# A change to a kernel

A Trainium2 kernel in raw Bass. Each change is traced through the code before it is run; then its result is given, and at the end why.

## The reference

~~~python
import numpy as np
import jax
import jax.numpy as jnp
def _softmax(x, axis=-1):
    return jax.nn.softmax(x, axis=axis)
def _gelu(x):
    return jax.nn.gelu(x, approximate=True)
def _silu(x):
    return jax.nn.silu(x)
def _sigmoid(x):
    return jax.nn.sigmoid(x)
def _layernorm(x, axis=-1, eps=1e-05):
    m = jnp.mean(x, axis=axis, keepdims=True)
    v = jnp.var(x, axis=axis, keepdims=True)
    return (x - m) / jnp.sqrt(v + eps)
def _scatter_add(tgt, idx, src, axis=0):
    return tgt.at[idx].add(src)
def _segment_sum(src, seg, n):
    return jax.ops.segment_sum(src, seg, n)
kernel_name = 'mk_adj_preln_d1_adj_r2_48ab88'
def setup_inputs(seed: int=0):
    np.random.seed(seed)
    _w = jnp.asarray
    def _rec_inputs():
        import jax
        import jax.numpy as jnp
        _gk = jax.random.key(seed)
        x = -0.0005207 + 1.001 * jax.random.normal(jax.random.fold_in(_gk, 1), (8192, 128), jnp.float32)
        _w = (1.0 + jnp.arange(8192, dtype=jnp.float32)) ** (-0.5)
        _w = _w / _w.mean()
        _pij = jnp.clip(0.00195312 * _w[:, None] * _w[None, :], 0.0, 1.0)
        _a = jax.random.uniform(jax.random.fold_in(_gk, 2), (8192, 8192)) < _pij
        adj = _a.astype(jnp.int32)
        return (x, adj)
    x, adj = _rec_inputs()
    def _L0_gnn_setup():
        import jax, jax.numpy as jnp
        import numpy as np
        ALPHA = 0.2
        NEG_INF = -9000000000000000.0
        key = jax.random.key(seed)
        k1, k2, k3, k4 = jax.random.split(key, 4)
        N, F_in, F_out = (4096, 128, 128)
        x = jax.random.normal(k1, (N, F_in), dtype=jnp.float32)
        adj = jax.random.randint(k2, (N, N), 0, 2, dtype=jnp.int32)
        W = jax.random.normal(k3, (F_in, F_out), dtype=jnp.float32) * (1.0 / np.sqrt(F_in))
        a = jax.random.normal(k4, (2 * F_out, 1), dtype=jnp.float32) * 0.05
        return {'x': x, 'adj': adj, 'W': W, 'a': a}
    _L0_gnn_all = _L0_gnn_setup()
    _L0_gnn_in = {k: v for k, v in _L0_gnn_all.items() if k in ('W', 'a')}
    del _L0_gnn_all
    return {'x': x, 'adj': adj, 'L0_gnn_W': _L0_gnn_in['W'], 'L0_gnn_a': _L0_gnn_in['a']}
def reference(x, adj, L0_gnn_W, L0_gnn_a):
    import jax
    import jax.numpy as jnp
    def _L0_gnn_ref(x, adj, W, a):
        import jax, jax.numpy as jnp
        import numpy as np
        ALPHA = 0.2
        NEG_INF = -9000000000000000.0
        h = x @ W
        F_out = h.shape[1]
        a1 = a[:F_out, 0]
        a2 = a[F_out:, 0]
        s1 = h @ a1
        s2 = h @ a2
        e = jax.nn.leaky_relu(s1[:, None] + s2[None, :], negative_slope=ALPHA)
        scores = jnp.where(adj > 0, e, NEG_INF)
        attention = jax.nn.softmax(scores, axis=1)
        h_prime = attention @ h
        return jax.nn.elu(h_prime)
    h = jnp.maximum(_layernorm(x, axis=-1), 0.0)
    x = x + _L0_gnn_ref(h, adj, L0_gnn_W, L0_gnn_a)
    return x
_drawn_inputs = setup_inputs
def setup_inputs(seed=0):
    import zlib
    import numpy as np
    out = dict(_drawn_inputs(seed))
    spreads = {}
    factors = {}
    for name, (base, spread) in spreads.items():
        noise = np.random.default_rng([zlib.crc32(name.encode()), seed]).standard_normal(out[name].shape)
        drawn = base * np.exp(spread * noise) if base else spread * noise
        out[name] = jnp.asarray(drawn.astype(out[name].dtype))
    for name, factor in factors.items():
        out[name] = (out[name] * factor).astype(out[name].dtype)
    return out
~~~

## The kernel

This version passes the check below. Parts that the changes do not touch are left out, as marked.

~~~python
import concourse.bass as bass
from concourse import mybir
from contextlib import ExitStack
dt = mybir.dt
ALU = mybir.AluOpType
ACT = mybir.ActivationFunctionType
AX = mybir.AxisListType
RMAX = bass.bass_isa.ReduceOp.max
ALPHA = 0.2
EPS = 1e-5
PLUS, MINUS = 0x20, 0x10
NOEDGE = PLUS | MINUS
PLUS4, MINUS4 = PLUS * 0x01010101, MINUS * 0x01010101
MINUS_RESCALE = 4.0
FP16_TOP = 32768.0
def build(nc, x, adj, W, a, out):
    N, F = x.shape
    P = 128
    NB = N // P
    NQ = 4
    QC = N // NQ
    NH = 2
    CC = QC // NH
    NS = 4
    NT = CC // 128
    NK = 4
    NJ = NH * NT * NK
    NI = NB // 2
    CH = 2 * NH
    R = F + 1
    CW = CC // 4
    G = NJ // NK
    XP = 4
    GP = G // XP
# ... lines 35 to 40 left out
    with ctx:
        def sb(name, shape, d):
            return ctx.enter_context(nc.sbuf_tensor(name, shape, d))
        def bank(name):
            return ctx.enter_context(nc.psum_tensor(name, [P, 512], f32))
        def sem(name):
            return ctx.enter_context(nc.semaphore(name))
# ... lines 48 to 53 left out
        s2row = sb("s2row", [P, QC], f32)
        s1bias = sb("s1bias", [P, NB, NS], f32)
        a_plus = sb("a_plus", [P, NB], f32)
# ... lines 57 to 59 left out
        mean_h = sb("mean_h", [P, F], f32)
# ... lines 61 to 78 left out
        small = sb("small", [P, 12], f32)
        hn_t_high = sb("hn_t_high", [P, G // 2, NK * P], f32)
        bexp = sb("bexp", [P, 2, NJ], f32)
        bscaled = sb("bscaled", [P, 2, NJ], f32)
# ... lines 83 to 89 left out
        low_start = 3 * NJ // 4 * 4 * R
        hn_t_low = uv_flat[:, low_start:low_start + N].bitcast(f32).rearrange("p (m n) -> p m n", n=NK * P)
        hn_t = [hn_t_low[:, m, :] for m in range(G // 2)] + [hn_t_high[:, m, :] for m in range(G // 2)]
        uv32 = hn[:, :, :, :].rearrange("p (i w) k f -> p i w k f", w=2)
# ... lines 94 to 109 left out
        misc_ps = acc_minus[1]
        mean_ps = acc_minus[1][:, 0:F]
        x_landed = [sem(f"x_landed{i}") for i in range(XP)]
        w_landed = sem("w_landed")
        adj_landed = [sem(f"adj_landed{q}") for q in range(CH)]
# ... lines 115 to 130 left out
        s1_spread_mm = sem("s1_spread_mm")
        s1bias_ready = sem("s1bias_ready")
        s1col_ready = sem("s1col_ready")
        minus_one = sem("minus_one")
        s2_mm = sem("s2_mm")
        s2_copied = sem("s2_copied")
        s2_step = sem("s2_step")
        s2max_ready = sem("s2max_ready")
        bexp_ready = sem("bexp_ready")
        aexp_ready = sem("aexp_ready")
        mean_step = sem("mean_step")
        mean_mm = sem("mean_mm")
        rstd_ready = sem("rstd_ready")
        s2_part = sem("s2_part")
        bscaled_ready = sem("bscaled_ready")
        den_ready = sem("den_ready")
        h_mm = sem("h_mm")
        uv32_ready = sem("uv32_ready")
        high_ready = sem("high_ready")
        low_pool = sem("low_pool")
        low_dve = sem("low_dve")
        noedge_dve = sem("noedge_dve")
        noedge_act = sem("noedge_act")
        signs_ready = sem("signs_ready")
        code_ready = sem("code_ready")
        code_turned = sem("code_turned")
        masks_ready = sem("masks_ready")
        chunk_summed = sem("chunk_summed")
        pair_factors = sem("pair_factors")
# ... lines 160 to 167 left out
        FINISH_STEPS = 10
        S_ACT = 1
        S_DVE = NS - S_ACT
        block = ctx.enter_context(nc.Block())
        def parity(n, q):
            return q % 2 if isinstance(n, int) and n == 0 else q // NH
        def half(n, q):
            return q // 2 if isinstance(n, int) and n == 0 else q % NH
        def load_adj(eng, n, q, quarters):
            for g in quarters:
                eng.dma_start(raw_slot[q][32 * g:32 * g + 32, :, :],
                              adj_view[g, half(n, q), :, 2 * n + parity(n, q), :, :]).then_inc(adj_landed[q], 16)
        def load_x(eng, i, quarters):
            for g in quarters:
                eng.dma_start(x_sb[:, GP * i:GP * (i + 1), g, :], x_quarters[g, :, GP * i:GP * (i + 1), :])\
                    .then_inc(x_landed[i], 16)
        def by_set(group):
            return group.rearrange("f (k g b) -> f k g b", k=NK, g=NQ)
        def by_node(bank_):
            return bank_[:, :].rearrange("f (g b k) -> f k g b", g=NQ, k=NK)
        def by_quarter(row, i):
            return row.rearrange("p (g t) -> p g t", g=NQ)[:, :, NK * XP * i:NK * XP * (i + 1)]
        def lows_pool(gr):
            return gr + 1 + (gr + 1) // 2
        def lows_dve(gr):
            return gr // 2 + 1
        def low_part(eng, gr, w):
            lo = uv[:, NK * gr:NK * gr + NK, 2 * R * w + R:2 * R * w + R + F]
            hi = uv[:, NK * gr:NK * gr + NK, 2 * R * w:2 * R * w + F]
            return eng.tensor_tensor(lo, uv32[:, gr % 2, w, :, :], hi, ALU.subtract)
        @block.sync
        def _(sp):
            sp.dma_start(w_sb[:, :], W).then_inc(w_landed, 16)
            for i in range(2):
                sp.dma_start(a_sb[:, i:i + 1], a[i * F:(i + 1) * F, :]).then_inc(w_landed, 16)
            for i in range(XP):
                load_x(sp, i, range(NQ))
            for q in range(CH):
                load_adj(sp, 0, q, range(NQ))
            def load_iteration(n):
                for q in range(CH):
                    sp.wait_ge(noedge_dve, CH * n + q - CH + 1)
                    sp.wait_ge(noedge_act, CH * n + q - CH + 1)
                    load_adj(sp, n, q, (0, 1))
# ... lines 212 to 228 left out
        def _(pool):
# ... lines 230 to 237 left out
            for i in range(XP):
                gr = GP * i + GP - 1
                part = slice(NQ * gr, NQ * gr + NQ)
                def along(row):
                    return ln[:, row, part].rearrange("p (g o) -> p g o", o=1).to_broadcast([P, NQ, F])
# ... lines 243 to 248 left out
                pool.tensor_tensor(hn[:, gr % 4, :, :], hn[:, gr % 4, :, :], along(7), ALU.mult)\
                    .then_inc(hn_pool, 1)
            pool.wait_ge(s2_step, 1)
            pool.partition_all_reduce(small[:, 1:2], small[:, 0:1], P, RMAX).then_inc(s2max_ready, 1)
            for gr in range(G):
                for w in range(1 + gr % 2):
# ... lines 255 to 257 left out
        def _(act):
            def edge_bytes(n, q, load=None, first=False):
                c = CH * n + q
                slot = q % 2
                if load is not None:
                    act.wait_ge(noedge_dve, c - 1)
                    act.wait_ge(noedge_act, c - 1)
                    load_adj(act, *load, (2, 3))
                act.wait_ge(adj_landed[q], 64 * n + 64)
                if not first:
                    act.wait_ge(code_turned, c - 1)
                act.activation(noedge[:, slot, S_DVE * CC:].bitcast(dt.int8),
                               raw_slot[q][:, S_DVE:, :].rearrange("p s c -> p (s c)"),
                               ACT.Sign, scale=2.0, bias=small[:, 7:8]).then_inc(noedge_act, 1)
            def signs(n, q, groups):
                h, slot = half(n, q), q % 2
                for s in groups:
                    act.activation(code[:, slot, s * CC:(s + 1) * CC], s2row[:, h * CC:(h + 1) * CC],
                                   ACT.Sign, bias=s1bias_at(n, q, s)).then_inc(signs_ready, 1)
            def chunk(n, q, load=None):
                edge_bytes(n, q, load)
                signs(n, q, range(NS))
            def s1bias_at(n, q, s):
                b = 2 * n + parity(n, q)
                return s1bias[:, bass.ds(b, 1), s:s + 1].rearrange("p b s -> p (b s)")
            def scale_plus(pair, par):
                first = isinstance(pair, int) and pair == 0
                act.wait_ge(chunk_summed, CH * pair + (3 + par if first else NH * par + NH))
                act.wait_ge(pair_factors, pair + 1)
                act.activation(scaled_plus[:, par, :], acc_plus[par][:, 0:2 * R], ACT.Copy,
                               scale=a_now[:, par:par + 1]).then_inc(plus_scaled, 1)
            def fetch_factors(pair):
                act.activation(a_now[:, :], a_plus[:, bass.ds(2 * pair, 2)], ACT.Copy)\
                    .then_inc(pair_factors, 1)
            def elu_exponential(pair):
                act.wait_ge(finish_step, FINISH_STEPS * pair + 8)
                act.activation(yexp[:, :, :], ymin[:, :, :], ACT.Exp).then_inc(elu_exp, 1)
            def root(i):
                part = slice(i * NB // XP, (i + 1) * NB // XP)
                act.wait_ge(var_ready, i + 1)
                act.activation(ln[:, 2, part], ln[:, 1, part], ACT.Sqrt).then_inc(root_ready, 1)
            def normalise(gr):
                act.wait_ge(rstd_ready, gr // GP + 1)
                if gr >= 4:
                    act.wait_ge(turned, gr - 3)
                for g in range(NQ):
                    b = NQ * gr + g
                    ins = act.activation(hn[:, gr % 4, g, :], x_sb[:, gr, g, :], ACT.Identity,
                                         scale=ln[:, 7, b:b + 1], bias=ln[:, 3, b:b + 1])
                ins.then_inc(hn_act, 1)
            def evacuate(gr):
                act.wait_ge(turned, gr + 1)
                act.activation(by_set(hn_t[gr]), by_node(work[gr % 4]), ACT.Relu,
                               accum_out=colsum[:, gr:gr + 1]).then_inc(evac_act, 1)
            def s2_rows(i):
                act.wait_ge(s2_mm, i + 1)
                act.activation(s2row[:, 512 * i:512 * (i + 1)].rearrange("p (m b k) -> p m k b", k=NK, b=32),
                               s2_ps[i % 2][:, :].rearrange("p (m k b) -> p m k b", k=NK, b=32),
                               ACT.Copy).then_inc(s2_copied, 1)
            root(0)
            for gr in range(G):
                if gr % GP == GP - 1:
                    if gr // GP + 1 < XP:
                        root(gr // GP + 1)
                else:
                    normalise(gr)
                if gr == 3:
                    act.wait_ge(weights_step, 4)
                    act.activation(small[:, 3:4], small[:, 2:3], ACT.Sqrt, scale=float(F)).then_inc(bound_root, 1)
                if gr >= 2 and gr % 2:
                    evacuate(gr - 2)
                if gr in (9, 13):
                    s2_rows(gr // 4 - 2)
            act.wait_ge(minus_one, 1)
            edge_bytes(0, 0, first=True)
            evacuate(G - 1)
            s2_rows(2)
            act.wait_ge(s1bias_ready, 1)
            signs(0, 0, (0, 1))
            s2_rows(3)
            signs(0, 0, (2, 3))
            def high_parts(gr):
                for w in range(2):
                    act.wait_ge(uv32_ready, 2 * gr + w + 1)
                    act.activation(uv[:, NK * gr:NK * gr + NK, 2 * R * w:2 * R * w + F],
                                   uv32[:, gr % 2, w, :, :], ACT.Copy).then_inc(high_ready, 1)
            act.wait_ge(s2_step, 3)
            act.activation(bexp[:, 0, :], s2_turned[:, :, 0], ACT.Exp, bias=small[:, 4:5]).then_inc(bexp_ready, 1)
            act.activation(bexp[:, 1, :], s2_turned[:, :, 0], ACT.Exp, bias=small[:, 5:6],
                           scale=ALPHA).then_inc(bexp_ready, 1)
            high_parts(0)
            edge_bytes(0, 1, first=True)
            high_parts(1)
            signs(0, 1, (0, 1))
            high_parts(2)
            signs(0, 1, (2, 3))
            high_parts(3)
            high_parts(4)
            high_parts(5)
            edge_bytes(0, 2, load=(1, 0))
            signs(0, 2, (0,))
            high_parts(6)
            signs(0, 2, (1, 2, 3))
            high_parts(7)
            high_parts(8)
            edge_bytes(0, 3, load=(1, 1))
            signs(0, 3, (0,))
            high_parts(9)
            signs(0, 3, (1, 2))
            high_parts(10)
            signs(0, 3, (3,))
            act.wait_ge(s2_step, 6)
            act.activation(a_plus[:, :], zmax[:, 1, :], ACT.Exp).then_inc(aexp_ready, 1)
            act.activation(a_minus[:, :], zmax[:, 2, :], ACT.Exp).then_inc(aexp_ready, 1)
            high_parts(11)
            high_parts(12)
            edge_bytes(1, 0, load=(1, 2))
            signs(1, 0, (0,))
            high_parts(13)
            signs(1, 0, (1, 2))
            high_parts(14)
            signs(1, 0, (3,))
            high_parts(15)
            chunk(1, 1, load=(1, 3))
            fetch_factors(0)
            scale_plus(0, 0)
            scale_plus(0, 1)
            chunk(1, 2, load=(2, 0))
            chunk(1, 3, load=(2, 1))
            elu_exponential(0)
            def iteration(n, last=False):
                chunk(n, 0, load=(n, 2))
                fetch_factors(n - 1)
                scale_plus(n - 1, 0)
                chunk(n, 1, load=(n, 3))
                chunk(n, 2, load=None if last else (n + 1, 0))
                scale_plus(n - 1, 1)
                chunk(n, 3, load=None if last else (n + 1, 1))
                elu_exponential(n - 1)
            with act.Fori(2, NI - 1) as n:
                iteration(n)
            iteration(NI - 1, last=True)
            act.wait_ge(plus_scaled, NB - 2)
            fetch_factors(NI - 1)
# ... lines 402 to 405 left out
        def _(dve):
            dve.memset(ones[:, :], 1.0).then_inc(ones_ready, 1)
            dve.memset(small[:, 7:8], -1.0).then_inc(minus_one, 1)
            step = [0]
            def after(ins):
                step[0] += 1
                ins.then_inc(stats_step, 1)
                dve.wait_ge(stats_step, step[0])
            def variances(i):
                part = slice(i * NB // XP, (i + 1) * NB // XP)
                dve.wait_ge(x_landed[i], 16 * NQ)
                for b in range(i * NB // XP, (i + 1) * NB // XP):
                    ins = dve.bn_stats(stats[:, b, :], x_sb[:, b // NQ, b % NQ, :])
                after(ins)
                mean_e, m2_e = stats[:, part, 1], stats[:, part, 2]
                mean_o, m2_o = stats[:, part, 4], stats[:, part, 5]
                dve.tensor_tensor(ln[:, 3, part], mean_e, mean_o, ALU.add)
                dve.tensor_tensor(ln[:, 4, part], mean_e, mean_o, ALU.subtract)
                after(dve.tensor_tensor(ln[:, 5, part], m2_e, m2_o, ALU.add))
                dve.tensor_scalar(ln[:, 0, part], ln[:, 3, part], 0.5, None, ALU.mult)
                dve.tensor_scalar(ln[:, 5, part], ln[:, 5, part], 1.0 / F, EPS, ALU.mult, ALU.add)
                after(dve.tensor_tensor(ln[:, 6, part], ln[:, 4, part], ln[:, 4, part], ALU.mult))
                dve.scalar_tensor_tensor(ln[:, 1, part], ln[:, 6, part], 0.25, ln[:, 5, part],
                                         ALU.mult, ALU.add).then_inc(var_ready, 1)
            def inverse_roots(i):
                part = slice(i * NB // XP, (i + 1) * NB // XP)
                dve.wait_ge(root_ready, i + 1)
                after(dve.reciprocal(ln[:, 3, part], ln[:, 2, part]))
                after(dve.tensor_tensor(ln[:, 4, part], ln[:, 3, part], ln[:, 3, part], ALU.mult))
                after(dve.tensor_tensor(ln[:, 5, part], ln[:, 4, part], ln[:, 1, part], ALU.mult))
                after(dve.tensor_scalar(ln[:, 6, part], ln[:, 5, part], -0.5, 1.5, ALU.mult, ALU.add))
                after(dve.tensor_tensor(ln[:, 7, part], ln[:, 6, part], ln[:, 3, part], ALU.mult))
                dve.scalar_tensor_tensor(ln[:, 3, part], ln[:, 0, part], -1.0, ln[:, 7, part],
                                         ALU.mult, ALU.mult).then_inc(rstd_ready, 1)
            def evacuate(groups):
                for gr in groups:
                    dve.wait_ge(turned, gr + 1)
                    dve.tensor_scalar(by_set(hn_t[gr]), by_node(work[gr % 4]), 0.0, None, ALU.max, ALU.add,
                                      accum_out=colsum[:, gr:gr + 1]).then_inc(evac_dve, 1)
            def weights():
                dve.wait_ge(w_landed, 48)
                dve.tensor_tensor(w_sq[:, :], w_sb[:, :], w_sb[:, :], ALU.mult).then_inc(weights_step, 1)
                dve.wait_ge(pe_weights, 1)
                dve.tensor_copy(w_t[:, :], misc_ps[:, 0:F]).then_inc(weights_step, 1)
            def weights_end():
                dve.wait_ge(ones_ready, 1)
                dve.wait_ge(pe_weights, 3)
                for i in range(2):
                    ins = dve.tensor_scalar(wa_rep[:, i, :], ones[:, 0:32], misc_ps[:, 128 + i:129 + i], None,
                                            ALU.mult)
                ins.then_inc(weights_step, 1)
                dve.reduce_max(small[:, 2:3], misc_ps[:, 256:256 + F], AX.X).then_inc(weights_step, 1)
            def bound():
                dve.wait_ge(bound_root, 1)
                dve.tensor_scalar(h_bound[:, :], small[:, 3:4], 1e-30, None, ALU.max).then_inc(weights_step, 1)
                dve.wait_ge(weights_step, 5)
                dve.reciprocal(small[:, 6:7], h_bound[:, :]).then_inc(weights_step, 1)
            def s1_turn(i):
                dve.wait_ge(s1_mm, i + 1)
                if i:
                    dve.wait_ge(s1_spread_mm, i)
                dve.transpose(s1_turned[:, :, :], s1_ps[:, :].rearrange("p (t a) -> p t a", a=32))\
                    .then_inc(s1_transposed, 1)
            def s1_copy(i):
                dve.wait_ge(s1_spread_mm, i + 1)
                dve.tensor_copy(by_quarter(s1bias[:, :, :].rearrange("p b s -> p (b s)"), i),
                                by_quarter(s1b_ps, i)).then_inc(s1bias_ready, 1)
            def s2_piece(i):
                dve.wait_ge(s2_copied, i + 1)
                if i == 0:
                    dve.wait_ge(hn_act, GP - 1)
                    dve.wait_ge(hn_pool, 1)
                part = s2row[:, 512 * i:512 * (i + 1)]
                dve.reduce_max(small[:, 8 + i:9 + i], part, AX.X).then_inc(s2_part, 1)
                dve.transpose(s2_turned[:, 16 * i:16 * (i + 1), :].rearrange("p (t k) a -> p t k a", k=NK),
                              part.rearrange("p (t b k) -> p t k b", b=32, k=NK)).then_inc(s2_part, 1)
            def denominators(h):
                sets = slice(NJ // NH * h, NJ // NH * (h + 1))
                for w in range(2):
                    dve.tensor_scalar(uv[:, sets, 2 * R * w + F], bexp[:, w, sets], FP16_TOP, None,
                                      ALU.mult).then_inc(den_ready, 1)
                dve.wait_ge(den_ready, 4 * h + 2)
                for w in range(2):
                    dve.scalar_tensor_tensor(uv[:, sets, 2 * R * w + R + F], bexp[:, w, sets], FP16_TOP,
                                             uv[:, sets, 2 * R * w + F], ALU.mult, ALU.subtract)\
                        .then_inc(den_ready, 1)
            def constants():
                dve.wait_ge(s1bias_ready, XP)
                for s in range(NS):
                    rows = slice(32 * s, 32 * s + 32)
                    ins = dve.tensor_copy(s1col[rows, :], s1bias[rows, :, s])
                ins.then_inc(s1col_ready, 1)
                dve.wait_ge(s1col_ready, 1)
                dve.tensor_scalar(zmax[:, 0, :], s1col[:, :], small[:, 1:2], None, ALU.add).then_inc(s2_step, 1)
                dve.wait_ge(s2_step, 4)
                dve.tensor_scalar(zmax[:, 1, :], zmax[:, 0, :], 1.0 - ALPHA, 0.0, ALU.mult, ALU.min)\
                    .then_inc(s2_step, 1)
                dve.tensor_scalar(zmax[:, 2, :], zmax[:, 0, :], ALPHA - 1.0, 0.0, ALU.mult, ALU.min)\
                    .then_inc(s2_step, 1)
            def edge_bytes(n, q, first=False):
                c = CH * n + q
                slot = q % 2
                dve.wait_ge(adj_landed[q], 64 * n + 64)
                if not first:
                    dve.wait_ge(code_ready, c - 1)
                dve.tensor_scalar(noedge[:, slot, 0:S_DVE * CC],
                                  raw_slot[q][:, 0:S_DVE, :].rearrange("p s c -> p (s c)"),
                                  0.0, float(NOEDGE), ALU.is_le, ALU.mult).then_inc(noedge_dve, 1)
            def codes(n, q):
                c = CH * n + q
                slot = q % 2
                dve.wait_ge(noedge_dve, c + 1)
                dve.wait_ge(noedge_act, c + 1)
                dve.wait_ge(signs_ready, NS * c + NS)
                dve.scalar_tensor_tensor(code_words[slot], code_words[slot], MINUS4, noedge_words[slot],
                                         ALU.bitwise_xor, ALU.bitwise_or).then_inc(code_ready, 1)
            def masks(n, q, first=False):
                c = CH * n + q
                slot = q % 2
                dve.wait_ge(code_ready, c + 1)
                if not first:
                    dve.wait_ge(chunk_summed, c - 1)
                dve.transpose(minus[:, slot, :].rearrange("p (t s a) -> p s t a", s=NS, a=32),
                              code_words[slot].rearrange("p (s t b) -> p s t b", s=NS, b=32))\
                    .then_inc(code_turned, 1)
                dve.wait_ge(code_turned, c + 1)
                dve.tensor_scalar(plus[:, slot, :], minus[:, slot, :], PLUS4, PLUS4,
                                  ALU.bitwise_and, ALU.bitwise_xor).then_inc(masks_ready, 1)
                dve.tensor_scalar(minus[:, slot, :], minus[:, slot, :], MINUS4, MINUS4,
                                  ALU.bitwise_and, ALU.bitwise_xor).then_inc(masks_ready, 1)
            def chunk(n, q):
                edge_bytes(n, q)
                codes(n, q)
                masks(n, q)
            def add_minus(b, par):
                dve.wait_ge(plus_scaled, b + 1)
                dve.scalar_tensor_tensor(both[:, par, :], acc_minus[par][:, 0:2 * R], a_minus[:, bass.ds(b, 1)],
                                         scaled_plus[:, par, :], ALU.mult, ALU.add).then_inc(both_added, 1)
                dve.wait_ge(both_added, b + 1)
                dve.tensor_tensor(sums[:, par, :], both[:, par, 0:R], both[:, par, R:2 * R],
                                  ALU.add).then_inc(sums_ready, 1)
            def finish(pair):
# ... lines 548 to 557 left out
                for par in range(2):
                    dve.tensor_scalar(fallback[:, par, :], mean_h[:, :], empty[:, par:par + 1], None,
                                      ALU.mult).then_inc(finish_step, 1)
                dve.wait_ge(finish_step, base + 6)
# ... lines 562 to 567 left out
            def finish_elu(pair):
                base = FINISH_STEPS * pair
                dve.wait_ge(elu_exp, pair + 1)
                dve.tensor_scalar(yexp[:, :, :], yexp[:, :, :], -1.0, None, ALU.add).then_inc(finish_step, 1)
                dve.wait_ge(finish_step, base + 9)
                dve.scalar_tensor_tensor(elu1[:, :, :], y[:, :, :], 0.0, yexp[:, :, :],
                                         ALU.max, ALU.add).then_inc(finish_step, 1)
                dve.wait_ge(finish_step, base + 10)
                dve.wait_ge(xres_landed, 16 * pair + 16)
            def put_result(pair, first=False):
                if not first:
                    dve.wait_ge(result_stored, 16 * pair)
                dve.tensor_tensor(result[:, :, :], elu1[:, :, :], xres[:, :, :], ALU.add)\
                    .then_inc(result_ready, 1)
            variances(0)
            inverse_roots(0)
            weights()
            variances(1)
            weights_end()
            inverse_roots(1)
            evacuate((0,))
            bound()
            variances(2)
            evacuate((2,))
            inverse_roots(2)
            evacuate((4,))
            variances(3)
            evacuate((6,))
            inverse_roots(3)
            s1_turn(0)
            evacuate((8,))
            s1_copy(0)
            edge_bytes(0, 0, first=True)
            evacuate((10,))
            s1_turn(1)
            s2_piece(0)
            evacuate((12,))
            s1_copy(1)
            s2_piece(1)
            evacuate((14,))
            s1_turn(2)
            dve.wait_ge(evac_act, G // 2)
            dve.wait_ge(evac_dve, G // 2)
            dve.reduce_sum(colmean[:, :], colsum[:, :], AX.X).then_inc(mean_step, 1)
            s1_copy(2)
            s2_piece(2)
            s1_turn(3)
            s2_piece(3)
            dve.wait_ge(s2_part, 8)
            dve.reduce_max(small[:, 0:1], small[:, 8:12], AX.X).then_inc(s2_step, 1)
            s1_copy(3)
            dve.tensor_scalar(colmean_rep[:, :], ones[:, :], colmean[:, :], 1.0 / N,
                              ALU.mult, ALU.mult).then_inc(mean_step, 1)
            dve.wait_ge(s2max_ready, 1)
            dve.tensor_scalar(small[:, 4:5], small[:, 1:2], -1.0, None, ALU.mult).then_inc(s2_step, 1)
            dve.tensor_scalar(small[:, 5:6], small[:, 1:2], -ALPHA, None, ALU.mult).then_inc(s2_step, 1)
            codes(0, 0)
            dve.wait_ge(bexp_ready, 2)
            dve.wait_ge(weights_step, 6)
            for w in range(2):
                dve.tensor_scalar(bscaled[:, w, :], bexp[:, w, :], small[:, 6:7], FP16_TOP,
                                  ALU.mult, ALU.mult).then_inc(bscaled_ready, 1)
            dve.wait_ge(bscaled_ready, 2)
            def scaled_factors(gr):
                dve.wait_ge(h_mm, gr + 1)
                if gr >= 2:
                    dve.wait_ge(low_pool, lows_pool(gr - 2))
                    if gr % 2 == 0:
                        dve.wait_ge(low_dve, lows_dve(gr - 2))
                h4 = work[gr % 4][:, :].rearrange("p (k f) -> p k f", k=NK)
                for w in range(2):
                    factor = bscaled[:, w, NK * gr:NK * gr + NK].rearrange("p (k o) -> p k o", o=1)\
                        .to_broadcast([P, NK, F])
                    dve.tensor_tensor(uv32[:, gr % 2, w, :, :], h4, factor, ALU.mult).then_inc(uv32_ready, 1)
            def low(gr):
                dve.wait_ge(high_ready, 2 * gr + 2)
                low_part(dve, gr, 1).then_inc(low_dve, 1)
            scaled_factors(0)
            denominators(0)
            low(0)
            masks(0, 0, first=True)
            scaled_factors(1)
            scaled_factors(2)
            edge_bytes(0, 1, first=True)
            low(2)
            scaled_factors(3)
            dve.wait_ge(mean_mm, 1)
            dve.tensor_copy(mean_h[:, :], mean_ps).then_inc(mean_step, 1)
            codes(0, 1)
            scaled_factors(4)
            masks(0, 1, first=True)
            scaled_factors(5)
            low(4)
            constants()
            scaled_factors(6)
            edge_bytes(0, 2)
            low(6)
            scaled_factors(7)
            dve.wait_ge(h_mm, G // 2)
            denominators(1)
            codes(0, 2)
            scaled_factors(8)
            low(8)
            masks(0, 2)
            scaled_factors(9)
            edge_bytes(0, 3)
            scaled_factors(10)
            codes(0, 3)
            masks(0, 3)
            low(10)
            scaled_factors(11)
            scaled_factors(12)
            low(12)
            scaled_factors(13)
            edge_bytes(1, 0)
            scaled_factors(14)
            low(14)
            scaled_factors(15)
            codes(1, 0)
            dve.wait_ge(aexp_ready, 2)
            dve.tensor_scalar(a_minus[:, :], a_minus[:, :], MINUS_RESCALE, None, ALU.mult).then_inc(aexp_ready, 1)
            masks(1, 0)
            dve.wait_ge(aexp_ready, 3)
            add_minus(0, 0)
            add_minus(1, 1)
            def iteration(n, first=False):
                if not first:
                    chunk(n, 0)
                chunk(n, 1)
                if not first:
                    add_minus(2 * n - 1, 1)
                finish(n - 1)
                chunk(n, 2)
                chunk(n, 3)
                finish_elu(n - 1)
                put_result(n - 1, first=first)
                add_minus(2 * n, 0)
            iteration(1, first=True)
            with dve.Fori(2, NI) as n:
                iteration(n)
# ... lines 708 to 712 left out
        def _(pe):
# ... lines 714 to 716 left out
            pe.wait_ge(weights_step, 2)
            pe.matmul(misc_ps[:, 256:256 + F], ones[:, :], w_sq[:, :], start=True, stop=True)\
                .then_inc(pe_weights, 1)
            pe.matmul(misc_ps[:, 128:130], w_t[:, :], a_sb[:, :], start=True, stop=True).then_inc(pe_weights, 1)
            def evacuated(upto):
                if upto >= 1:
                    pe.wait_ge(evac_dve, (upto + 1) // 2)
                if upto >= 2:
                    pe.wait_ge(evac_act, upto // 2)
            def scores_along(i):
                evacuated(4 * i + 4)
                if i >= 2:
                    pe.wait_ge(s2_copied, i - 1)
                part = hn_t_low if i < 2 else hn_t_high[:, :, :]
                view = part.rearrange("f m (k g b) -> f g (m k) b", k=NK, g=NQ)
                first = GP * NK * (i % 2)
                for g in range(NQ):
                    ins = pe.matmul(s2_ps[i % 2][32 * g:32 * g + 32, :], wa_rep[:, 1, :],
                                    view[:, g, first:first + GP * NK, :], start=True, stop=True)
                ins.then_inc(s2_mm, 1)
                if i:
                    pe.wait_ge(s1_transposed, i)
                view = part.rearrange("f m (k g b) -> f g m b k", k=NK, g=NQ)
                first = GP * (i % 2)
                for g in range(NQ):
                    ins = pe.matmul(s1_ps[32 * g:32 * g + 32, :], wa_rep[:, 0, :],
                                    view[:, g, first:first + GP, :, :], start=True, stop=True)
                ins.then_inc(s1_mm, 1)
            def s1_spread(i):
                pe.wait_ge(s1_transposed, i + 1)
                pe.wait_ge(ident_ready, 2 + NQ * NQ)
                for g in range(NQ):
                    ins = pe.matmul(by_quarter(s1b_ps, i)[:, g, :], sel[:, g, :, :].rearrange("p q a -> p (q a)"),
                                    s1_turned[:, :, 0], start=True, stop=True)
                ins.then_inc(s1_spread_mm, 1)
            def h_group(gr):
                if gr >= 4:
                    pe.wait_ge(uv32_ready, 2 * gr - 6)
                for k in range(NK):
                    ins = pe.matmul(work[gr % 4][:, P * k:P * (k + 1)], hn_t[gr][:, P * k:P * (k + 1)],
                                    w_sb[:, :], start=True, stop=True)
                ins.then_inc(h_mm, 1)
            for gr in range(G):
                if gr % GP == GP - 1:
                    pe.wait_ge(hn_pool, gr // GP + 1)
                else:
                    pe.wait_ge(hn_act, gr + 1 - gr // GP)
                evacuated(gr - 3)
                for k in range(NQ):
                    ins = pe.transpose(work[gr % 4][:, P * k:P * (k + 1)], hn[:, gr % 4, k, :], ident[:, :])
                ins.then_inc(turned, 1)
                if gr == GP + 2:
                    pe.wait_ge(weights_step, 4)
                if gr % GP == 2 and gr >= GP:
                    scores_along(gr // GP - 1)
                if gr % GP == 3 and gr >= GP:
                    s1_spread(gr // GP - 1)
            scores_along(XP - 1)
            for gr in range(4):
                h_group(gr)
            s1_spread(XP - 1)
            pe.wait_ge(mean_step, 2)
            pe.matmul(mean_ps, colmean_rep[:, :], w_sb[:, :], start=True, stop=True).then_inc(mean_mm, 1)
            plus8 = [plus[:, i, :].bitcast(dt.float8e4).rearrange("p (t i k) -> p t k i", t=NT, k=NK)
                     for i in range(2)]
            minus8 = [minus[:, i, :].bitcast(dt.float8e4).rearrange("p (t i k) -> p t k i", t=NT, k=NK)
                      for i in range(2)]
            def products(par, slot, gr):
                for k in range(NK):
                    j = NK * gr + k
                    ends = dict(start=(j == 0), stop=(j == NJ - 1))
                    pe.matmul(acc_plus[par][:, 0:2 * R], plus8[slot][:, gr % NT, k, :], uv[:, j, 0:2 * R], **ends)
                    ins = pe.matmul(acc_minus[par][:, 0:2 * R], minus8[slot][:, gr % NT, k, :],
                                    uv[:, j, 2 * R:4 * R], **ends)
                return ins
            def chunk(n, q):
                pe.wait_ge(masks_ready, 2 * CH * n + 2 * q + 2)
                pe.ldweights(uv[:, 0, 0:P], tile_position=(0, 0))
                for t in range(NT):
                    ins = products(q // NH, q % 2, NT * (q % NH) + t)
                ins.then_inc(chunk_summed, 1)
            pe.wait_ge(s2_copied, XP)
            pe.wait_ge(s1bias_ready, XP)
            def first_products(par, gr):
                pe.wait_ge(low_pool, lows_pool(gr))
                pe.wait_ge(low_dve, lows_dve(gr))
                if gr % NT == 0:
                    pe.wait_ge(den_ready, 4 * (gr // NT) + 4)
                    pe.wait_ge(masks_ready, 4 * (gr // NT) + 2 * par + 2)
                ins = products(par, par, gr)
                if gr % NT == NT - 1:
                    ins.then_inc(chunk_summed, 1)
            for first in range(0, G, NT):
                for gr in range(first, first + 4):
                    first_products(0, gr)
                    if gr + 4 < G:
                        h_group(gr + 4)
                if first == 0:
                    pe.wait_ge(mean_step, 3)
                for gr in range(first + 4, first + 8):
                    first_products(0, gr)
                    first_products(1, gr - 4)
                    if gr + 4 < G:
                        h_group(gr + 4)
                for gr in range(first + 4, first + 8):
                    first_products(1, gr)
            with pe.Fori(1, NI) as n:
# ... lines 824 to 827 left out
_INS = ['x', 'adj', 'L0_gnn_W', 'L0_gnn_a']
def kernel(**inputs):
# ... lines 830 to 834 left out
    for name in _INS:
        arr = _np.ascontiguousarray(inputs[name])
        arrays[f"in_{name}_dram"] = arr
        args.append(nc.dram_tensor(f"in_{name}_dram", arr.shape, mybir.dt.from_np(arr.dtype),
                                   kind="ExternalInput").ap())
    args.append(nc.dram_tensor("out_dram", tuple(inputs['x'].shape), dt.float32, kind="ExternalOutput").ap())
# ... lines 841 to 844 left out
~~~

## The check

Each version is built for the chip and then run in the instruction-level simulator with its race detector on. The run must end, and the outputs must be finite and agree with the reference within bounds. A version can fail by a data race, a semaphore race, a deadlock, NaN or inf, wrong values, a read of memory that it has not written, or a refusal by the build. The simulator fills memory that was never written with NaN and refuses most reads of bytes that still belong to an earlier tile.

## Change 1, to the kernel above

~~~diff
--- before.py
+++ after.py
@@ -141,7 +141,8 @@
         mean_step = sem("mean_step")
         mean_mm = sem("mean_mm")
         rstd_ready = sem("rstd_ready")
-        s2_part = sem("s2_part")
+        s2_maxima = sem("s2_maxima")
+        s2_turned_parts = sem("s2_turned_parts")
         bscaled_ready = sem("bscaled_ready")
         den_ready = sem("den_ready")
         h_mm = sem("h_mm")
@@ -316,11 +317,10 @@
                                ACT.Copy).then_inc(s2_copied, 1)
             root(0)
             for gr in range(G):
-                if gr % GP == GP - 1:
-                    if gr // GP + 1 < XP:
-                        root(gr // GP + 1)
-                else:
+                if gr % GP != GP - 1:
                     normalise(gr)
+                if gr % GP == 1 and gr // GP + 1 < XP:
+                    root(gr // GP + 1)
                 if gr == 3:
                     act.wait_ge(weights_step, 4)
                     act.activation(small[:, 3:4], small[:, 2:3], ACT.Sqrt, scale=float(F)).then_inc(bound_root, 1)
@@ -341,6 +341,7 @@
                     act.wait_ge(uv32_ready, 2 * gr + w + 1)
                     act.activation(uv[:, NK * gr:NK * gr + NK, 2 * R * w:2 * R * w + F],
                                    uv32[:, gr % 2, w, :, :], ACT.Copy).then_inc(high_ready, 1)
+            act.wait_ge(s2_turned_parts, XP)
             act.wait_ge(s2_step, 3)
             act.activation(bexp[:, 0, :], s2_turned[:, :, 0], ACT.Exp, bias=small[:, 4:5]).then_inc(bexp_ready, 1)
             act.activation(bexp[:, 1, :], s2_turned[:, :, 0], ACT.Exp, bias=small[:, 5:6],
@@ -348,37 +349,40 @@
             high_parts(0)
             edge_bytes(0, 1, first=True)
             high_parts(1)
-            signs(0, 1, (0, 1))
+            signs(0, 1, (0,))
             high_parts(2)
-            signs(0, 1, (2, 3))
+            signs(0, 1, (1, 2))
             high_parts(3)
+            signs(0, 1, (3,))
             high_parts(4)
+            edge_bytes(0, 2, load=(1, 0))
             high_parts(5)
-            edge_bytes(0, 2, load=(1, 0))
             signs(0, 2, (0,))
             high_parts(6)
-            signs(0, 2, (1, 2, 3))
+            signs(0, 2, (1, 2))
             high_parts(7)
+            signs(0, 2, (3,))
             high_parts(8)
             edge_bytes(0, 3, load=(1, 1))
+            high_parts(9)
             signs(0, 3, (0,))
-            high_parts(9)
+            high_parts(10)
             signs(0, 3, (1, 2))
-            high_parts(10)
+            high_parts(11)
             signs(0, 3, (3,))
+            high_parts(12)
+            edge_bytes(1, 0, load=(1, 2))
+            high_parts(13)
+            signs(1, 0, (0,))
+            high_parts(14)
+            signs(1, 0, (1,))
+            high_parts(15)
+            signs(1, 0, (2, 3))
             act.wait_ge(s2_step, 6)
             act.activation(a_plus[:, :], zmax[:, 1, :], ACT.Exp).then_inc(aexp_ready, 1)
             act.activation(a_minus[:, :], zmax[:, 2, :], ACT.Exp).then_inc(aexp_ready, 1)
-            high_parts(11)
-            high_parts(12)
-            edge_bytes(1, 0, load=(1, 2))
-            signs(1, 0, (0,))
-            high_parts(13)
-            signs(1, 0, (1, 2))
-            high_parts(14)
-            signs(1, 0, (3,))
-            high_parts(15)
             chunk(1, 1, load=(1, 3))
+            act.wait_ge(aexp_ready, 1)
             fetch_factors(0)
             scale_plus(0, 0)
             scale_plus(0, 1)
@@ -470,15 +474,16 @@
                 dve.wait_ge(s1_spread_mm, i + 1)
                 dve.tensor_copy(by_quarter(s1bias[:, :, :].rearrange("p b s -> p (b s)"), i),
                                 by_quarter(s1b_ps, i)).then_inc(s1bias_ready, 1)
-            def s2_piece(i):
+            def s2_largest(i):
                 dve.wait_ge(s2_copied, i + 1)
+                dve.reduce_max(small[:, 8 + i:9 + i], s2row[:, 512 * i:512 * (i + 1)], AX.X).then_inc(s2_maxima, 1)
+            def s2_turn(i):
                 if i == 0:
                     dve.wait_ge(hn_act, GP - 1)
                     dve.wait_ge(hn_pool, 1)
-                part = s2row[:, 512 * i:512 * (i + 1)]
-                dve.reduce_max(small[:, 8 + i:9 + i], part, AX.X).then_inc(s2_part, 1)
                 dve.transpose(s2_turned[:, 16 * i:16 * (i + 1), :].rearrange("p (t k) a -> p t k a", k=NK),
-                              part.rearrange("p (t b k) -> p t k b", b=32, k=NK)).then_inc(s2_part, 1)
+                              s2row[:, 512 * i:512 * (i + 1)].rearrange("p (t b k) -> p t k b", b=32, k=NK))\
+                    .then_inc(s2_turned_parts, 1)
             def denominators(h):
                 sets = slice(NJ // NH * h, NJ // NH * (h + 1))
                 for w in range(2):
@@ -584,44 +589,52 @@
             weights()
             variances(1)
             weights_end()
+            evacuate((0,))
             inverse_roots(1)
-            evacuate((0,))
             bound()
             variances(2)
             evacuate((2,))
             inverse_roots(2)
             evacuate((4,))
             variances(3)
+            inverse_roots(3)
             evacuate((6,))
-            inverse_roots(3)
             s1_turn(0)
+            edge_bytes(0, 0, first=True)
             evacuate((8,))
+            s2_largest(0)
+            s2_turn(0)
             s1_copy(0)
-            edge_bytes(0, 0, first=True)
             evacuate((10,))
             s1_turn(1)
-            s2_piece(0)
+            s2_largest(1)
+            s2_turn(1)
             evacuate((12,))
             s1_copy(1)
-            s2_piece(1)
+            edge_bytes(0, 1, first=True)
             evacuate((14,))
             s1_turn(2)
+            s2_largest(2)
+            s2_turn(2)
+            s2_largest(3)
+            dve.wait_ge(s2_maxima, XP)
+            dve.reduce_max(small[:, 0:1], small[:, 8:12], AX.X).then_inc(s2_step, 1)
+            s2_turn(3)
+            s1_turn(3)
             dve.wait_ge(evac_act, G // 2)
             dve.wait_ge(evac_dve, G // 2)
             dve.reduce_sum(colmean[:, :], colsum[:, :], AX.X).then_inc(mean_step, 1)
-            s1_copy(2)
-            s2_piece(2)
-            s1_turn(3)
-            s2_piece(3)
-            dve.wait_ge(s2_part, 8)
-            dve.reduce_max(small[:, 0:1], small[:, 8:12], AX.X).then_inc(s2_step, 1)
-            s1_copy(3)
+            dve.wait_ge(mean_step, 1)
             dve.tensor_scalar(colmean_rep[:, :], ones[:, :], colmean[:, :], 1.0 / N,
                               ALU.mult, ALU.mult).then_inc(mean_step, 1)
+            dve.wait_ge(s2_turned_parts, XP)
             dve.wait_ge(s2max_ready, 1)
             dve.tensor_scalar(small[:, 4:5], small[:, 1:2], -1.0, None, ALU.mult).then_inc(s2_step, 1)
             dve.tensor_scalar(small[:, 5:6], small[:, 1:2], -ALPHA, None, ALU.mult).then_inc(s2_step, 1)
+            s1_copy(2)
+            s1_copy(3)
             codes(0, 0)
+            masks(0, 0, first=True)
             dve.wait_ge(bexp_ready, 2)
             dve.wait_ge(weights_step, 6)
             for w in range(2):
@@ -645,38 +658,36 @@
             scaled_factors(0)
             denominators(0)
             low(0)
-            masks(0, 0, first=True)
             scaled_factors(1)
             scaled_factors(2)
-            edge_bytes(0, 1, first=True)
+            dve.wait_ge(mean_mm, 1)
+            dve.tensor_copy(mean_h[:, :], mean_ps).then_inc(mean_step, 1)
             low(2)
             scaled_factors(3)
-            dve.wait_ge(mean_mm, 1)
-            dve.tensor_copy(mean_h[:, :], mean_ps).then_inc(mean_step, 1)
             codes(0, 1)
             scaled_factors(4)
             masks(0, 1, first=True)
+            low(4)
             scaled_factors(5)
-            low(4)
+            edge_bytes(0, 2)
+            scaled_factors(6)
+            low(6)
             constants()
-            scaled_factors(6)
-            edge_bytes(0, 2)
-            low(6)
             scaled_factors(7)
             dve.wait_ge(h_mm, G // 2)
             denominators(1)
             codes(0, 2)
             scaled_factors(8)
             low(8)
+            scaled_factors(9)
             masks(0, 2)
-            scaled_factors(9)
             edge_bytes(0, 3)
             scaled_factors(10)
-            codes(0, 3)
-            masks(0, 3)
             low(10)
             scaled_factors(11)
+            codes(0, 3)
             scaled_factors(12)
+            masks(0, 3)
             low(12)
             scaled_factors(13)
             edge_bytes(1, 0)
@@ -684,9 +695,9 @@
             low(14)
             scaled_factors(15)
             codes(1, 0)
+            masks(1, 0)
             dve.wait_ge(aexp_ready, 2)
             dve.tensor_scalar(a_minus[:, :], a_minus[:, :], MINUS_RESCALE, None, ALU.mult).then_inc(aexp_ready, 1)
-            masks(1, 0)
             dve.wait_ge(aexp_ready, 3)
             add_minus(0, 0)
             add_minus(1, 1)
@@ -744,6 +755,8 @@
                 ins.then_inc(s1_mm, 1)
             def s1_spread(i):
                 pe.wait_ge(s1_transposed, i + 1)
+                if i:
+                    pe.wait_ge(s1bias_ready, i)
                 pe.wait_ge(ident_ready, 2 + NQ * NQ)
                 for g in range(NQ):
                     ins = pe.matmul(by_quarter(s1b_ps, i)[:, g, :], sel[:, g, :, :].rearrange("p q a -> p (q a)"),
@@ -769,11 +782,12 @@
                     pe.wait_ge(weights_step, 4)
                 if gr % GP == 2 and gr >= GP:
                     scores_along(gr // GP - 1)
-                if gr % GP == 3 and gr >= GP:
-                    s1_spread(gr // GP - 1)
+                if gr % GP == 0 and gr >= 2 * GP:
+                    s1_spread(gr // GP - 2)
             scores_along(XP - 1)
             for gr in range(4):
                 h_group(gr)
+            s1_spread(XP - 2)
             s1_spread(XP - 1)
             pe.wait_ge(mean_step, 2)
             pe.matmul(mean_ps, colmean_rep[:, :], w_sb[:, :], start=True, stop=True).then_inc(mean_mm, 1)
~~~

### Trace

1. The diff, hunk by hunk.
   - Semaphores: `s2_part` splits into `s2_maxima` and `s2_turned_parts`.
   - ACT group loop: `root(i+1)` moves from gr%4==3 to gr%4==1 (ln row 2, `root_ready`).
   - ACT: a wait `s2_turned_parts >= XP` before the bexp exponentials. `high_parts`, `signs` and `edge_bytes` are re-interleaved, the a_plus/a_minus exponentials go after `high_parts(15)`, and a wait `aexp_ready >= 1` precedes `fetch_factors(0)`.
   - DVE: `s2_piece` splits into `s2_largest` (small 8..11) and `s2_turn` (s2_turned).
   - DVE prologue: `evacuate((0,))`, `edge_bytes(0,0)` and `(0,1)`, and `colmean_rep` move earlier. `s1_copy(2)` and `s1_copy(3)` move after the s2 maximum, and `masks(0,0)` moves earlier.
   - DVE main part: `low`, `codes`, `masks` and the mean copy are re-ordered.
   - PE: `s1_spread(i)` waits for `s1bias_ready >= i`, goes to gr 8 and 12, and then runs after the h groups for i = 2, 3.

2. Constants: N=8192, QC=2048, CC=1024, NT=8, NJ=64, G=16, GP=XP=4, CH=4.

3. Does the moved `root` deadlock? `root(1)` at gr 1 waits `var_ready >= 2`. DVE reaches `variances(1)` after `weights()`, which waits only for `w_landed` and for `pe_weights >= 1`. `evacuate((0,))` before `inverse_roots(1)` needs `turned >= 1`, that is `normalise(0)`, which `rstd_ready` 1 has released. `root(2)` at gr 5 needs `variances(2)`, after `bound()`; its `bound_root` comes from ACT at gr 3. `root(3)` at gr 9 needs `variances(3)`, after `evacuate((4,))`, `turned >= 5`. No cycle.

4. Do the split s2 semaphores count correctly? Each gets four increments, all from DVE. `dve.wait_ge(s2_maxima, XP)` precedes the reduction of small[8:12]; ACT waits for four transposes before reading `s2_turned`. `s2_turn(0)` keeps the hn waits. Row 3 is copied by ACT after `signs(0,0,(0,1))`, which needs `s1bias_ready >= 1`, given by `s1_copy(0)`. Every count can be reached.

5. Does the late `s1_copy(2)` block PE? PE after the group loop: `scores_along(3)` (s1_transposed 3), h groups 0 to 3, `s1_spread(2)` (s1_transposed 3, s1bias_ready 2). DVE `s1_turn(3)` needs s1_mm 4 and s1_spread_mm 3, both given by then. DVE goes on through s2max_ready (Pool needs s2_step 1, already given) to `s1_copy(2)`, which makes s1bias_ready 3 and releases `s1_spread(3)`. No cycle. The new wait also keeps `s1_spread(i)` from writing the s1b bank while `s1_copy(i-1)` reads it.

6. What does `s1_copy(3)` still overlap? In the old order DVE ran `s1_copy(3)` and then `colmean_rep`, whose increment takes mean_step to 2. The new order is `colmean_rep` (mean_step 2), later `s1_copy(2)`, then `s1_copy(3)`. PE runs

   `s1_spread(XP - 1)`
   `pe.wait_ge(mean_step, 2)`
   `pe.matmul(mean_ps, colmean_rep[:, :], w_sb[:, :], ...)`.

   At that point mean_step has been 2 since before `s1_copy(2)`, so the mean product issues directly behind the last spread. DVE's `s1_copy(3)`, released by s1_spread_mm 4, reads `s1b_ps` at the same time. `pe.wait_ge(s1bias_ready, XP)` stands after the mean product, so it does not close this.

7. Are `s1b_ps` and `mean_ps` in one bank? The declaration of `s1b_ps` is left out, but the printed use limits it. `mean_ps` is `acc_minus[1][:, 0:F]`. The Trainium skill's PSUM page gives 8 banks of 512 fp32 per partition. `work[gr % 4]` takes four, `acc_plus` and `acc_minus` two each: all eight. `s2_ps[0]`, `s2_ps[1]` and `s1_ps` are written 512 columns wide, so they fill three of the four accumulator banks. The work banks are rewritten by transposes throughout. Could `s1b_ps` share the `s1_ps` bank? In the passing code `scores_along(i+1)` rewrites `s1_ps` after `s1_transposed` alone, not after `s1_copy(i)`, so that would race there; the s2 banks are fully rewritten in the same way. The remaining place is the fourth accumulator bank; if that is `acc_minus[1]`, beside `misc_ps`, 256 columns fit next to the 128 of the mean.

8. Does it matter that the columns are disjoint? The same PSUM page states that a TensorE write and a VectorE read in one bank and quadrant collide even at different columns, and that the chip does not arbitrate. Both accesses cover all 128 partitions. The old order closed the pair through mean_step; no printed line does so now.

9. The re-interleaved main part, for deadlock. codes(0,1) needs signs_ready 8; ACT's last sign follows `high_parts(3)`, uv32_ready 8, given by `scaled_factors(3)` before it. masks(0,2) needs chunk_summed 1, from `first_products(0,7)`: low_pool 12 and low_dve 4, where `low(6)` is done and `high_parts(7)` needs only `scaled_factors(7)`. codes(0,3) needs `high_parts(11)`, uv32_ready 24, from `scaled_factors(11)` before it. scaled_factors(12) needs h_mm 13, and PE's `first_products(0,8)` needs masks_ready 6, from masks(0,2). codes(1,0) needs signs after `high_parts(15)`, uv32_ready 32, met. masks(1,0) needs chunk_summed 3, from `first_products(0,15)`, whose `first_products(1,8)` needs masks_ready 8 from masks(0,3). All are reached.

10. Slot reuse. ACT `edge_bytes(0,2)` waits code_turned 1 before slot 0 is rewritten; the loads `(1,0)`, `(1,1)`, `(1,2)` wait noedge counts 1, 2, 3. `aexp_ready >= 1` can only be met first by ACT's own a_plus exponential, since DVE's increment waits for 2. The early `edge_bytes(0,1)` and `masks(0,0)` write buffers whose declarations are left out, so overlaps there are not judged.

11. Weighing: semaphore counts close and no cycle shows. What remains is the mean product in `acc_minus[1]` against DVE's `s1_copy(3)`, two accesses, likely to one bank, that nothing orders, on every schedule. The bank of `s1b_ps` is inferred from the eight-bank budget, which leaves a little doubt. The forecast is a data race through a PSUM bank conflict.

Verdict before the run: it fails with a data race (chance of passing: 10 in 100).

### Result

The version passed the check.

## Why change 1 passed

A near version failed with a data race:

~~~text
RaceCondition: Single-core race (core 0)
READ(a_plus) without proper synchronization with prior op WRITE(a_plus) which is Activation instruction #131, but this READ is only synchronized with Activation instructions through #125.
Prior Instruction I-510 : ACT Activation wait:S[s2_step]>=6 out=[dt.float32@a_plus_set:[[64, 128], [1, 64]]] in=[dt.float32@zmax_set+64:[[192, 128], [1, 64]], 0, 1, 0] func=ActivationFunctionType.Exp  update:S[aexp_ready]++1
Current Instruction I-523 : ACT Activation out=[dt.float32@a_now_set:[[2, 128], [1, 2]]] in=[dt.float32@a_plus_set:[[64, 128], [1, 2]], 0, 1, 0] func=ActivationFunctionType.Copy  update:S[pair_factors]++1
~~~

From that version to this one:

~~~diff
--- before.py
+++ after.py
@@ -383,4 +383,5 @@
             act.activation(a_minus[:, :], zmax[:, 2, :], ACT.Exp).then_inc(aexp_ready, 1)
             chunk(1, 1, load=(1, 3))
+            act.wait_ge(aexp_ready, 1)
             fetch_factors(0)
             scale_plus(0, 0)
~~~

The near version broke where ACT reads its own exponentials. Change 1 moves the `a_plus` and `a_minus` exponentials behind `high_parts(15)` and `signs(1, 0, (2, 3))`, so only `chunk(1, 1, load=(1, 3))` separates them from `fetch_factors(0)`, which reads `a_plus`. That chunk's waits concern earlier work: `noedge_dve` and `noedge_act` at 4, `adj_landed`, and `code_turned` at 4.

The near version lacks `act.wait_ge(aexp_ready, 1)`. Its message names the pair: I-510 writes `a_plus`, I-523 reads it, and the reader is synchronised with Activation instructions only through #125 while the writer is #131. The added wait closes this. Its first increment can only be the `a_plus` exponential, because DVE's own increment follows `dve.wait_ge(aexp_ready, 2)`.

Before change 1, later waits protected the read: `high_parts(14)` followed the exponentials on ACT, DVE's `low(14)` waited for its `high_ready`, and `high_parts(15)` then waited for the `uv32_ready` that DVE gave after it.

The deciding rule comes from the message: issue order on ACT does not cover a same-engine read after a write. The VectorE page of the Trainium skill supports it with stale reads measured on trn2 between consecutive instructions; here other activations stand between the two, and what a chip would read is not shown.

The trace in hindsight. Step 11 is where the forecast went wrong, in taking the pair for a data race that the check would report. It rested on step 7, which placed `s1b_ps` in `acc_minus[1]` by elimination, though its declaration is not printed. The run reported no race for `s1_copy(3)` and the mean product. Whether their banks differ or the checker accepts disjoint columns of one bank is not shown, and a chip was not run, so the pass does not settle that pair there. Step 6's missing order does stand: `mean_step` reaches 2 before `s1_copy(3)`.

Step 10 handled the real risk only as a count: "`aexp_ready >= 1` can only be met first by ACT's own a_plus exponential". That is true, but the step never asked why ACT waits on itself. Following the moved exponentials to `fetch_factors` and listing the waits between them would have shown that the new line is essential.

To carry over. When a write is moved closer to a read on the same ScalarE queue, list the waits left between the two and check that one covers the write's completion. A bank shared only by inference is a doubt, not a certain fault.
